# Low half of expert 1's first weight matrix moved from the attention tail to the expert phase, and the early token selection placed later

A Trainium2 kernel in raw Bass, reviewed for correctness before it was run.

## The reference

~~~python
import numpy as np
import jax
import jax.numpy as jnp
def _softmax(x, axis=-1):
    return jax.nn.softmax(x, axis=axis)
def _gelu(x):
    return jax.nn.gelu(x, approximate=True)
def _silu(x):
    return jax.nn.silu(x)
def _sigmoid(x):
    return jax.nn.sigmoid(x)
def _layernorm(x, axis=-1, eps=1e-05):
    m = jnp.mean(x, axis=axis, keepdims=True)
    v = jnp.var(x, axis=axis, keepdims=True)
    return (x - m) / jnp.sqrt(v + eps)
def _scatter_add(tgt, idx, src, axis=0):
    return tgt.at[idx].add(src)
def _segment_sum(src, seg, n):
    return jax.ops.segment_sum(src, seg, n)
kernel_name = 'mk_seq_postln_d1_jaxref_r4_dfec09'
def setup_inputs(seed: int=0):
    np.random.seed(seed)
    _w = jnp.asarray
    def _L0_attn_setup():
        import jax, jax.numpy as jnp
        import numpy as np
        B, T, C = (4, 512, 256)
        NUM_HEADS = 16
        OUT_DIM = 256
        HEAD_DIM = OUT_DIM // NUM_HEADS
        key = jax.random.key(seed)
        kx, kk, kq, kv, kp = jax.random.split(key, 5)
        return {'x': jax.random.normal(kx, (B, T, C), dtype=jnp.float32), 'W_key': jax.random.normal(kk, (OUT_DIM, C), dtype=jnp.float32), 'W_query': jax.random.normal(kq, (OUT_DIM, C), dtype=jnp.float32), 'W_value': jax.random.normal(kv, (OUT_DIM, C), dtype=jnp.float32), 'W_proj': jax.random.normal(kp, (OUT_DIM, OUT_DIM), dtype=jnp.float32)}
    _L0_attn_in = _L0_attn_setup()
    def _L0_ffn_setup():
        import jax, jax.numpy as jnp
        import numpy as np
        DIM = 256
        NUM_EXPERTS = 8
        HIDDEN = 1024
        CAP_FACTOR = 2.0
        B, S = (4, 512)
        key = jax.random.key(seed)
        ks = jax.random.split(key, 6)
        scale_r = 1.0 / np.sqrt(DIM)
        scale_1 = 1.0 / np.sqrt(DIM)
        scale_2 = 1.0 / np.sqrt(HIDDEN)
        return {'x': jax.random.normal(ks[0], (B, S, DIM), dtype=jnp.float32), 'router_w': jax.random.uniform(ks[1], (NUM_EXPERTS, DIM), jnp.float32, -scale_r, scale_r), 'w1': jax.random.uniform(ks[2], (NUM_EXPERTS, DIM, HIDDEN), jnp.float32, -scale_1, scale_1), 'b1': jax.random.uniform(ks[3], (NUM_EXPERTS, HIDDEN), jnp.float32, -scale_1, scale_1), 'w2': jax.random.uniform(ks[4], (NUM_EXPERTS, HIDDEN, DIM), jnp.float32, -scale_2, scale_2), 'b2': jax.random.uniform(ks[5], (NUM_EXPERTS, DIM), jnp.float32, -scale_2, scale_2)}
    _L0_ffn_in = _L0_ffn_setup()
    _d = {'L0_attn_x': _L0_attn_in['x'], 'L0_attn_W_key': _L0_attn_in['W_key'], 'L0_attn_W_query': _L0_attn_in['W_query'], 'L0_attn_W_value': _L0_attn_in['W_value'], 'L0_attn_W_proj': _L0_attn_in['W_proj'], 'L0_ffn_router_w': _L0_ffn_in['router_w'], 'L0_ffn_w1': _L0_ffn_in['w1'], 'L0_ffn_b1': _L0_ffn_in['b1'], 'L0_ffn_w2': _L0_ffn_in['w2'], 'L0_ffn_b2': _L0_ffn_in['b2']}
    _x0 = _d['L0_attn_x']
    _d['L0_attn_x'] = jax.random.normal(jax.random.fold_in(jax.random.key(seed), 1), (8, 512, 256), dtype=_x0.dtype)
    del _x0
    return _d
def reference(L0_attn_x, L0_attn_W_key, L0_attn_W_query, L0_attn_W_value, L0_attn_W_proj, L0_ffn_router_w, L0_ffn_w1, L0_ffn_b1, L0_ffn_w2, L0_ffn_b2):
    def _L0_attn_ref(x, W_key, W_query, W_value, W_proj):
        import jax, jax.numpy as jnp
        import numpy as np
        B, T, C = (4, 512, 256)
        NUM_HEADS = 16
        OUT_DIM = 256
        HEAD_DIM = OUT_DIM // NUM_HEADS
        b, t, c = x.shape
        h, hd = (NUM_HEADS, HEAD_DIM)
        inv_sqrt_c = c ** (-0.5)
        def proj(W):
            return jnp.einsum('btc,oc->bto', x, W).reshape(b, t, h, hd).transpose(0, 2, 1, 3) * inv_sqrt_c
        k = proj(W_key)
        q = proj(W_query)
        v = proj(W_value)
        scores = jnp.einsum('bhqd,bhkd->bhqk', q, k) * hd ** (-0.5)
        causal = jnp.tril(jnp.ones((t, t), dtype=bool))
        scores = jnp.where(causal, scores, -jnp.inf)
        weight = jax.nn.softmax(scores, axis=-1)
        out = jnp.einsum('bhqk,bhkd->bhqd', weight, v)
        out = out.transpose(0, 2, 1, 3).reshape(b, t, h * hd)
        out = jnp.einsum('bto,po->btp', out, W_proj) * W_proj.shape[-1] ** (-0.5)
        return out
    def _L0_ffn_ref(x, router_w, w1, b1, w2, b2):
        import jax, jax.numpy as jnp
        import numpy as np
        DIM = 256
        NUM_EXPERTS = 8
        HIDDEN = 1024
        CAP_FACTOR = 2.0
        B, S = (4, 512)
        Bz, Sz, Dz = x.shape
        E = router_w.shape[0]
        capacity = max(1, int(Sz * CAP_FACTOR / E) + 1)
        scores = jax.nn.softmax(jnp.einsum('bsd,ed->bse', x, router_w), axis=-1)
        scores_t = jnp.swapaxes(scores, 1, 2)
        gate_vals, sel_idx = jax.lax.top_k(scores_t, capacity)
        b_idx = jnp.arange(Bz)[:, None, None]
        tokens = x[b_idx, sel_idx]
        h = jnp.einsum('becd,edh->bech', tokens, w1) + b1[None, :, None, :]
        h = jax.nn.gelu(h, approximate=False)
        y = jnp.einsum('bech,ehd->becd', h, w2) + b2[None, :, None, :]
        gated = y * gate_vals[..., None]
        out = jnp.zeros_like(x).at[b_idx, sel_idx].add(gated)
        return out
    x = L0_attn_x
    x = _layernorm(x + _L0_attn_ref(x, L0_attn_W_key, L0_attn_W_query, L0_attn_W_value, L0_attn_W_proj), axis=-1)
    x = _layernorm(x + _L0_ffn_ref(x, L0_ffn_router_w, L0_ffn_w1, L0_ffn_b1, L0_ffn_w2, L0_ffn_b2), axis=-1)
    return x
_drawn_inputs = setup_inputs
def setup_inputs(seed=0):
    import zlib
    import numpy as np
    out = dict(_drawn_inputs(seed))
    spreads = {}
    factors = {'L0_ffn_b1': 8.0, 'L0_ffn_b2': 8.0}
    for name, (base, spread) in spreads.items():
        noise = np.random.default_rng([zlib.crc32(name.encode()), seed]).standard_normal(out[name].shape)
        drawn = base * np.exp(spread * noise) if base else spread * noise
        out[name] = jnp.asarray(drawn.astype(out[name].dtype))
    for name, factor in factors.items():
        out[name] = (out[name] * factor).astype(out[name].dtype)
    return out
~~~

## The kernel before

This version passed the check below.

Parts that the change does not touch are left out, as marked.

~~~python
import numpy as np
import concourse.bass as bass
from concourse import mybir
from contextlib import ExitStack
F32 = mybir.dt.float32
F32R = mybir.dt.float32r
BF16 = mybir.dt.bfloat16
I32 = mybir.dt.int32
U32 = mybir.dt.uint32
ALU = mybir.AluOpType
ACT = mybir.ActivationFunctionType
AX = mybir.AxisListType
P = 128
B, T, C = 8, 512, 256
H, D = 16, 16
E, HID = 8, 1024
CAP = int(T * 2.0 / E) + 1
KC = C // P
TT = T // P
KH = HID // P
PAIRS = H // 2
GROUPS = H // 4
VW = 32
BIG_NEG = -1.0e30
EPS = 1e-5
S_SCALE = float(C) ** -1 * float(D) ** -0.5
O_SCALE = float(C) ** -0.5 * float(C) ** -0.5
K_PARTS = (0, 0, 1, 1, 0, 2)
Q_PARTS = (0, 1, 0, 1, 2, 0)
BLOCKS = len(K_PARTS) + len(Q_PARTS)
KQ = len(K_PARTS) * D
KM = KQ + 3
ST_UNITS = (((0, 0, 0),), ((0, 1, 0), (0, 3, 384)), ((0, 2, 0), (1, 2, 256)), ((1, 0, 0),), ((1, 1, 0), (1, 3, 384)))
UP = len(ST_UNITS)
ST_AT = {(h, kb): (u, c) for u, unit in enumerate(ST_UNITS) for h, kb, c in unit}
N_UNITS = [(qb, h - heads + 1, heads) for h in range(H) for qb, heads in ((3, 1), (2, 1), (1, 2), (0, 4)) if (h + 1) % heads == 0]
NU = len(N_UNITS)
N_QUARTER = NU // 4
ST_RING, N_RING, PT_RING = 2, 3, 4
STAGES = (
# ... lines 41 to 64 left out
    (3, 0, 'nmcut', 1, 0),
    (2, 9, 'lexp', -1, 0),
    (2, 9, 'x1', -1, 0),
    (3, 0, 'x1', -1, 1),
    (3, 1, 'x1', -1, 2),
    (3, 2, 'x1', -1, 3),
    (3, 2, 'score', -1, 0),
    (3, 4, 'nm', 1, 0),
    (3, 3, 'onorm', 0, 1),
    (3, 5, 'split', 3, 0),
)
SECOND_AT = (
    (1, 3, 'qk', 0),
    (1, 7, 'qk', 1),
    (2, 1, 'qk', 2),
    (2, 5, 'qk', 3),
    (2, 7, 'v', 0),
    (2, 8, 'v', 1),
)
NAT_LEAD = 3
HH = H // 2
HALF = T // 2
B_AT = 64
EARLY = 6
ROUNDS = -(-CAP // 8)
PIECES = 4
CUT_AT = [(B - 1, 12 + 3 * piece) for piece in range(2 * PIECES)]
NEXT_CUT_AT, NEXT_LOW_AT = ((B, 24), (B, 25)), (B, 26)
SCORE_AT = {'lexp': (3, 8), 'score': (3, 9)}
PICK_AT = ((B - 2, 33), (B - 2, 35), (B, 3))
ROUND_AT = [(B - 1, place) for place in (11, 12, 14, 15, 17, 18, 20, 21, 23, 24, 26, 27, 29, 31, 33, 35, 37)]
STARTED = [(-2, stage, n) for stage in ("qk", "v", "stack") for n in range(4)]
STARTED += [(-1, stage, n) for stage in ("qk", "v") for n in range(4)]
STARTED += [(-1, "stack", 0), (-1, "nmcut", 0), (-1, "nm", 0)]
AV_PLACES = (4, 5, 6, 7)
BY_ACT = ("qk", "v", "nm", "ot")
BY_DVE = ("onorm", "proj", "pick", "picked")
def steps():
    for i in range(-3, B + 1):
        for g in range(4):
            nat_b, nat_0 = (4 * i + g + NAT_LEAD) // 4, (4 * i + g + NAT_LEAD) % 4 * N_QUARTER
            for k in range(10):
                if (i, g, k) == (-1, 3, 0):
                    yield "nmcut", 0, 0
                    yield "v", 1, 2
                    yield "v", 1, 3
                    yield "nm", 0, 0
                if 0 <= i < B:
                    yield "st", i, (2 * g) * UP + k
                if 0 <= nat_b < B:
                    for n in range(N_QUARTER * k // 10, N_QUARTER * (k + 1) // 10):
                        yield "nat", nat_b, nat_0 + n
                group = i * GROUPS + g - 1
                if k in AV_PLACES and 0 <= group < B * GROUPS:
                    yield "av", group, AV_PLACES.index(k)
                if (i, g, k) == (-2, 0, 0):
                    for stage, n in (("qk", 0), ("qk", 1), ("stack", 0), ("centre", 0), ("qk", 2), ("qk", 3), ("v", 0), ("v", 1), ("v", 2), ("v", 3)):
                        yield stage, 0, n
                if (i, g, k) == (-1, 2, 0):
                    yield "fold", 0, 0
                for gg, kk, stage, ahead, n in STAGES:
                    if i == B - 1:
                        gg, kk = SCORE_AT.get(stage, (gg, kk))
                    if (gg, kk) == (g, k) and 0 <= i + ahead < B and (i, stage, n) not in STARTED:
                        yield stage, i + ahead, n
                for gg, kk, stage, n in SECOND_AT:
                    if i == -1 and (gg, kk) == (g, k):
                        yield stage, 1, n
                        if (stage, n) == ("qk", 1):
                            yield "stack", 1, 0
                place = 10 * g + k
                if (i, place) == PICK_AT[0]:
                    yield "halved", 0, 0
                if (i, place) == PICK_AT[1]:
                    yield "pick", 0, 0
                if (i, place) in ROUND_AT:
                    yield "round", 0, ROUND_AT.index((i, place))
                if (i, place) in CUT_AT:
                    yield "cut", 0, CUT_AT.index((i, place))
                if (i, place) == (B - 1, 39):
                    yield "load", 1, 0
                if (i, place) in NEXT_CUT_AT:
                    yield "cut", 1, NEXT_CUT_AT.index((i, place))
                if (i, place) == NEXT_LOW_AT:
                    yield "low", 1, 0
                if (i, place) == PICK_AT[2]:
                    yield "picked", 0, 0
                    yield "joined", 0, 0
                    yield "fetch", 0, 0
def numbers(stages):
    return {x: n for n, x in enumerate(x for x in steps() if x[0] in stages)}
def pick_round(nc, link, pool, best, at, r):
    src, eight = pool[r % 2], slice(8 * r, 8 * r + 8)
    link(nc.vector.max(best[:, eight], src[:, :]))
    link(nc.vector.max_index(at[:, eight], best[:, eight], src[:, :]))
    if r + 1 < ROUNDS:
        link(nc.vector.match_replace(pool[(r + 1) % 2][:, :], best[:, eight], src[:, :], -1.0))
def take_halves(nc, halves, scores, seqs):
    n = (seqs.stop - seqs.start) * E
    for half in range(2):
        yield nc.vector.tensor_copy(halves[:, :, half * B_AT:half * B_AT + n],
                                    scores[:, 2 * half:2 * half + 2, seqs, :].rearrange("p t b e -> p t (b e)"))
def put_halves(nc, ps, halves, n, ident):
    for t in range(2):
        ins = nc.tensor.transpose(ps[0:B_AT + n, t * P:(t + 1) * P], halves[:, t, 0:B_AT + n], ident[:, :])
    return ins
def turn_halves(nc, ps, best_f, best, n, ident):
    rows = B_AT + n
    for row, first, last, at in ((P, 0, 1, 0), (1, P, 0, 4 * n + B_AT)):
        for x, begin, col in ((best_f, first, 0), (best, first, n), (best, last, 3 * n), (best_f, last, 2 * n)):
            ins = nc.tensor.transpose(ps[0:row, at + col:at + col + rows], x[:, begin:begin + row], ident[0:rows, 0:rows])
    return ins
def piece_of(part, name, piece):
    if name == "w1":
        return part[:, piece * KC // PIECES, (piece % 2) * HID // 2:(piece % 2 + 1) * HID // 2]
    return part[:, piece * KH // PIECES:(piece + 1) * KH // PIECES, :]
def weight_parts(ahead, name, slot):
    m, n = (KC, HID) if name == "w1" else (KH, C)
    both = ahead[name][:, slot, :].bitcast(F32R).rearrange("p (i m n) -> p i m n", i=2, m=m)
    return both[:, 0, :, :], both[:, 1, :, :]
def attention(nc, block, both, ctx, xt_d, x_d, wqkv_d, wp_d, wpn_d, rw_d, x1_d, acc_d, ident, mirror, halves, scores, chosen, w1_d, w2_d, b1_d, ahead):
    def sb(name, shape, dt):
        return ctx.enter_context(nc.sbuf_tensor(name, shape, dt))
    def pb(name, shape, dt=F32):
        return ctx.enter_context(nc.psum_tensor(name, shape, dt))
    def sem(name):
        return both.enter_context(nc.semaphore(name))
# ... lines 192 to 197 left out
    tri = sb("tri", [P, 4, P], BF16)
    xt = ahead["w1_raw"][:, 0, :].rearrange("p (k n) -> p k n", k=KC)
    qk_f = ahead["w1_raw"][:, 1, :].rearrange("p (a n) -> p a n", a=2)
    w2_flat = ahead["w2_raw"][:, :, :].rearrange("p m c -> p (m c)")
    parts = w2_flat[:, 0:3 * T].bitcast(BF16).rearrange("p (a i n) -> p a i n", a=2, i=3)
    qk_r = w2_flat[:, 3 * T:4 * T]
    xt_hi = sb("xt_hi", [P, KC, T], F32R)
    xt_lo = sb("xt_lo", [P, KC, T], F32R)
    kst = ahead["w1"][0:KM, :, :].bitcast(BF16).rearrange("p a (h n) -> p a h n", h=H)
    qst = ahead["w2"][0:KM, :, :].bitcast(BF16).rearrange("p a (h n) -> p a h n", h=H)
    vaug = sb("vaug", [P, 3, TT, H, VW], F32)
# ... lines 209 to 296 left out
    part_d = nc.dram_tensor("part_d", [2, 2, 3, 2, P, T], BF16).ap()
# ... lines 298 to 306 left out
    def _(sp):
# ... lines 308 to 317 left out
        for stage, b, n in steps():
# ... lines 319 to 336 left out
            elif stage == "stack":
# ... lines 338 to 347 left out
                if (b, n) == (B - 1, 1):
                    sp.wait_ge(x_split, B)
                    sp.wait_ge(qk_rest, 4 * B)
                    sp.dma_start(ahead["b1"][:, :, :], b1_d.rearrange("p (e m) -> p e m", e=E)).then_inc(ahead["b1_in"], 16)
                    sp.dma_start(ahead["w1_raw"][:, :, :], w1_d[0].rearrange("(k p) n -> p k n", p=P)).then_inc(ahead["w1_in"], 16)
                    sp.dma_start(ahead["w2_raw"][:, :, :], w2_d[0].rearrange("(k p) n -> p k n", p=P)).then_inc(ahead["w2_in"], 16)
            elif stage == "picked":
# ... lines 355 to 357 left out
            elif stage == "load":
                sp.wait_ge(ahead["w1_cut"], PIECES)
                sp.dma_start(ahead["w1_raw"][:, :, :], w1_d[1].rearrange("(k p) n -> p k n", p=P)).then_inc(ahead["w1_in"], 16)
                sp.wait_ge(ahead["w2_cut"], PIECES)
                sp.dma_start(ahead["w2_raw"][:, :, :], w2_d[1].rearrange("(k p) n -> p k n", p=P)).then_inc(ahead["w2_in"], 16)
            elif stage == "x1" and n == TT - 1 and b < B - 1:
# ... lines 364 to 367 left out
    def _(pool):
# ... lines 369 to 388 left out
        for stage, b, n in steps():
# ... lines 390 to 397 left out
            elif stage == "qk" and b:
# ... lines 399 to 404 left out
                link(nc.gpsimd.tensor_tensor(parts[:, tile % 2, 1, :], qk_f[:, tile % 2, :], parts[:, tile % 2, 0, :], ALU.subtract))
                nc.gpsimd.tensor_tensor(parts[:, tile % 2, 2, :], qk_r[:, :], parts[:, tile % 2, 1, :], ALU.subtract).then_inc(qk_rest, 1)
            elif stage == "split":
                pool.wait_ge(x_hi, b + 1)
                nc.gpsimd.tensor_tensor(xt_lo[:, :, :], xt[:, :, :], xt_hi[:, :, :].bitcast(F32), ALU.subtract).then_inc(x_split, 1)
                if b == 0:
                    link(nc.gpsimd.memset(vaug[:, :, :, :, D:VW], 0.0))
# ... lines 412 to 416 left out
            elif stage == "rstd":
# ... lines 418 to 422 left out
                link(nc.gpsimd.tensor_tensor(shift[:, :], mv[:, :, 0], rstd[:, :], ALU.mult))
                nc.gpsimd.tensor_tensor(shift[:, :], zero[:, :], shift[:, :], ALU.subtract).then_inc(rstd_ready, 1)
            elif stage == "cut" and b == 0:
                w, piece = n // PIECES, n % PIECES
                name, raw, cut = ("w1", "w2")[w], ahead[("w1_raw", "w2_raw")[w]], ahead[("w1_cut", "w2_cut")[w]]
                hi, lo = weight_parts(ahead, name, 0)
                pool.wait_ge(ahead[("w1_top", "w2_top")[w]], piece + 1)
                nc.gpsimd.tensor_tensor(piece_of(lo, name, piece), piece_of(raw, name, piece),
                                        piece_of(hi, name, piece).bitcast(F32), ALU.subtract).then_inc(cut, 1)
            elif stage == "fetch":
                pool.wait_ge(dve_free, dve_no[("picked", 0, 0)] + 1)
# ... lines 434 to 439 left out
    def _(act):
# ... lines 441 to 450 left out
        for stage, b, n in steps():
# ... lines 452 to 467 left out
            elif stage == "cut" and b == 0:
# ... lines 469 to 472 left out
                hi, _ = weight_parts(ahead, name, 0)
                nc.scalar.activation(piece_of(hi, name, piece), piece_of(raw, name, piece), ACT.Copy).then_inc(ahead[("w1_top", "w2_top")[w]], 1)
            elif stage == "cut":
                act.wait_ge(ahead[("w1_in", "w2_in")[n]], 32)
                act.wait_ge(st_done, B * PAIRS * UP)
                hi, _ = weight_parts(ahead, ("w1", "w2")[n], 1)
                nc.scalar.activation(hi, ahead[("w1_raw", "w2_raw")[n]][:, :, :], ACT.Copy).then_inc(ahead[("w1_top", "w2_top")[n]], PIECES)
            elif stage == "av" and n == 3:
                act.wait_ge(av_done, b + 1)
# ... lines 482 to 521 left out
    def _(dve):
# ... lines 523 to 529 left out
        link(nc.vector.tensor_copy(w_hi[:, :, 0:3 * C], raw))
        nc.vector.tensor_tensor(w_lo[:, :, 0:3 * C], raw, w_hi[:, :, 0:3 * C].bitcast(F32), ALU.subtract).then_inc(w_split, 1)
        def logits(b):
            u = scores[:, :, b, :]
            dve.wait_ge(dve_free, dve_no[("proj", b, TT - 1)] + 1)
            link(nc.vector.tensor_reduce(out=lmax[:, :], in_=u, axis=AX.X, op=ALU.max))
            if b >= 1:
                dve.wait_ge(lexp, b)
            link(nc.vector.tensor_tensor(lg[:, :, :], u, lmax[:, :].unsqueeze(2).to_broadcast([P, TT, E]), ALU.subtract))
            dve.wait_ge(rstd_ready, b + 1)
            nc.vector.tensor_tensor(lg[:, :, :], lg[:, :, :], rstd[:, :].unsqueeze(2).to_broadcast([P, TT, E]), ALU.mult).then_inc(lg_ready, 1)
# ... lines 541 to 546 left out
        for stage, b, n in steps():
# ... lines 548 to 564 left out
            elif stage == "qk" and b == 0:
# ... lines 566 to 569 left out
                if n >= 2:
                    dve.wait_ge(parts_out[n % 2], 48 * (n // 2))
                link(nc.vector.tensor_tensor(qk_r[:, :], qk_f[:, n % 2, :], parts[:, n % 2, 0, :], ALU.subtract))
                link(nc.vector.tensor_tensor(parts[:, n % 2, 1, :], qk_f[:, n % 2, :], parts[:, n % 2, 0, :], ALU.subtract))
                nc.vector.tensor_tensor(parts[:, n % 2, 2, :], qk_r[:, :], parts[:, n % 2, 1, :], ALU.subtract).then_inc(qk_rest, 1)
            elif stage == "centre":
                dve.wait_ge(rw_mean, 2)
                mean = av_ps[:, 0:E].unsqueeze(1).to_broadcast([P, KC, E])
                link(nc.vector.tensor_tensor(rw[:, :, :], rw[:, :, :], mean, ALU.subtract))
                link(nc.vector.tensor_copy(w_hi[:, :, 3 * C:3 * C + E], rw[:, :, :]))
                nc.vector.tensor_tensor(w_lo[:, :, 3 * C:3 * C + E], rw[:, :, :], w_hi[:, :, 3 * C:3 * C + E].bitcast(F32),
                                        ALU.subtract).then_inc(rw_split, 1)
            elif stage == "fold":
                dve.wait_ge(rw_fold, 1)
                nc.vector.tensor_copy(wp[:, :, C:C + E], av_ps[:, 0:KC * E].rearrange("p (k e) -> p k e", k=KC)).then_inc(wp_ready, 1)
            elif stage == "nmcut":
# ... lines 586 to 589 left out
                link(nc.vector.tensor_copy(nm3[:, :, 0, :], mine))
                link(nc.vector.tensor_tensor(nmax_r[:, :, :], mine, nm3[:, :, 0, :], ALU.subtract))
                link(nc.vector.tensor_copy(nm3[:, :, 1, :], nmax_r[:, :, :]))
                nc.vector.tensor_tensor(nm3[:, :, 2, :], nmax_r[:, :, :], nm3[:, :, 1, :], ALU.subtract).then_inc(nm_parts, 1)
            elif stage == "onorm":
                src = ps[:, :].rearrange("p (t j v) -> p t j v", t=TT, j=4)
                link(nc.vector.reciprocal(rden[:, :, :], src[:, :, :, D]))
                if b >= 1 and n == 0:
                    dve.wait_ge(act_ready, act_no[("ot", b - 1, 1)] + 1)
                dst = o_nat[:, :, 4 * D * n:4 * D * (n + 1)].rearrange("p t (j d) -> p t j d", j=4)
                nc.vector.tensor_tensor(dst, src[:, :, :, 0:D], rden[:, :, :].unsqueeze(3).to_broadcast([P, TT, 4, D]), ALU.mult).then_inc(dve_free, 1)
            elif stage == "proj":
                if n == 0:
                    dve.wait_ge(res_in[b % 2], 16 * (b // 2 + 1))
                row, u = res[:, b % 2, n, :], scores[:, n, b, :]
                nc.vector.scalar_tensor_tensor(out=row, in0=ps[:, 0:C], scalar=O_SCALE, in1=row, op0=ALU.mult, op1=ALU.add).then_inc(dve_step, 1)
                made[0] += 1
                nc.vector.scalar_tensor_tensor(out=u, in0=ps[:, C:C + E], scalar=O_SCALE, in1=u,
                                               op0=ALU.mult, op1=ALU.add).then_inc(dve_free, 1)
                dve.wait_ge(dve_step, made[0])
                link(nc.vector.bn_stats(stats[:, n, :], row))
                if n == TT - 1:
                    if b >= 1:
                        dve.wait_ge(rstd_ready, b)
                    for t in range(TT):
                        nc.vector.bn_aggr(mv[:, t, :], stats[:, t, :]).then_inc(dve_step, 1)
                    made[0] += TT
                    dve.wait_ge(dve_step, made[0])
                    nc.vector.tensor_scalar_add(ve[:, :], mv[:, :, 1], EPS).then_inc(var_ready, 1)
            elif stage == "logit" and b < B - 1:
                logits(b)
            elif stage == "low":
                hi, lo = weight_parts(ahead, "w1", 1)
                dve.wait_ge(ahead["w1_top"], 2 * PIECES)
                for piece in range(PIECES):
                    nc.vector.tensor_tensor(piece_of(lo, "w1", piece), piece_of(ahead["w1_raw"], "w1", piece),
                                            piece_of(hi, "w1", piece).bitcast(F32), ALU.subtract).then_inc(ahead["w1_cut"], 1)
            elif stage == "halved":
                dve.wait_ge(bases, 3)
                dve.wait_ge(scored, EARLY)
                for ins in take_halves(nc, halves, scores, slice(0, EARLY)):
                    ins.then_inc(halved, 1)
            elif stage == "pick":
                nc.vector.tensor_copy(row_pool[0][:, :], ps[0:both_halves, 0:HALF]).then_inc(dve_free, 1)
                dve.wait_ge(dve_free, dve_no[(stage, b, n)] + 1)
            elif stage == "round":
                pick_round(nc, link, row_pool, best, best_at, n)
                if n == ROUNDS - 1:
                    nc.vector.tensor_copy(best_f[:, :], best_at[:, :]).then_inc(best_ready, 1)
            elif stage == "picked":
                nc.vector.tensor_copy(sides[:, :], ps[:, 0:4 * early + B_AT]).then_inc(sides_in, 1)
                nc.vector.tensor_copy(ends[:, :], ps[0:1, 4 * early + B_AT:8 * early + 2 * B_AT]).then_inc(sides_in, 1)
            elif stage == "joined":
                ps = stage_bank("picked", b, n)
                second = [ps[:, at * early:(at + 1) * early] for at in range(2)]
                gate = chosen["gate"][:, 0:EARLY, :].rearrange("p b e -> p (b e)")
                dve.wait_ge(sides_in, 2)
                dve.wait_ge(mirrored, 1)
                nc.vector.tensor_tensor(first_side[:, :], sides[:, early:2 * early], second[1], ALU.is_ge).then_inc(dve_step, 1)
                nc.vector.tensor_tensor(gate, sides[:, early:2 * early], second[1], ALU.max).then_inc(dve_step, 1)
                nc.vector.scalar_tensor_tensor(no[:, :], sides[:, 0:early], -float(HALF), second[0], ALU.add, ALU.subtract).then_inc(dve_step, 1)
                made[0] += 3
                dve.wait_ge(dve_step, made[0])
                link(nc.vector.tensor_tensor(no[:, :], no[:, :], first_side[:, :], ALU.mult))
# ... lines 654 to 658 left out
                nc.vector.tensor_tensor(end_gate[:, :], a_by, b_by, ALU.max).then_inc(left_out, 1)
                nc.vector.scalar_tensor_tensor(end_no[:, :], a_no, -float(HALF), b_no, ALU.add, ALU.subtract).then_inc(dve_step, 1)
                made[0] += 2
                dve.wait_ge(dve_step, made[0])
# ... lines 663 to 667 left out
    def _(pe):
        pe.wait_ge(w_split, 1)
        for stage, b, n in steps():
            if stage in BY_ACT + BY_DVE:
# ... lines 672 to 675 left out
                elif turn_no[(stage, b, n)] >= 2:
                    before = banked[turn_no[(stage, b, n)] - 2]
                    if before[0] in BY_ACT:
                        pe.wait_ge(act_free, act_no[before] + 1)
                    else:
                        pe.wait_ge(dve_free, dve_no[before] + 1)
            if stage == "st":
# ... lines 683 to 710 left out
            elif stage == "av":
                seq, group = b // GROUPS, b % GROUPS
                if n == 0:
                    pe.wait_ge(masked, (2 * b + 2) * UP)
                    if b:
                        pe.wait_ge(av_out, b)
                    else:
                        pe.wait_ge(wp_ready, 1)
                    if group == 0:
# ... lines 720 to 799 left out
LEFT = B
CHUNKS = ((0, 1, 2), (3, 4, 5), (6, 7, LEFT))
NC = len(CHUNKS)
LATE = B - EARLY
JOBS = [(0, 0), (0, 1), (1, 0), (1, 1), (0, 2), (1, 2)] + [(e, c) for e in range(2, E - 1) for c in range(NC)]
JOBS += [(E - 1, c) for c in (2, 0, 1)]
NQ = len(JOBS)
H_RING, Y_RING, TOK_RING, G_RING = 3, 2, 3, 3
TURN_AT, FETCH_AT = 6, 5
LO_BY_POOL = 2
PICKED_AT, JOINED_AT = (2, 1), (2, 2)
ROWS_AT, LAST_ROWS_AT = (-1, 3), (-1, 3)
ROUNDS_IN = (3, 8, 6)
DOWN_AT = (2, 5, 8)
SHORT_DOWN_AT = (0, 1, 3)
def reach(tile):
    return EARLY * T if tile < EARLY else B * T
def rows_of(tile):
    return B if tile == LEFT else P
def job(q):
    e, c = JOBS[q]
    return e, CHUNKS[c], sum(rows_of(j) for j in CHUNKS[c])
FIRST_JOB = {e: min(q for q in range(NQ) if JOBS[q][0] == e) for e in range(E)}
LAST_JOB = {e: max(q for q in range(NQ) if JOBS[q][0] == e) for e in range(E)}
ON_CHIP = CHUNKS[JOBS[NQ - 1][1]]
FINISH = [((NQ - 2, 0), "load", 6), ((NQ - 2, 1), "load", 7), ((NQ - 2, 2), "norm", 6), ((NQ - 2, 4), "norm", 7)]
FINISH += [((NQ - 2, 8), "load", b) for b in (0, 1, 2) + ON_CHIP]
FINISH += [((NQ - 2, 8), "norm", 0), ((NQ - 2, 9), "norm", 1), ((NQ - 1, 4), "norm", 2)]
ON_CHIP_AT = [((NQ - 3, 1), "place", 0)] + [((NQ - 2, 2 + 2 * n), "spot", b) for n, b in enumerate(ON_CHIP)]
ON_CHIP_AT += [((NQ - 1, 7), "spread", ON_CHIP[0]), ((NQ - 1, 7), "norm", ON_CHIP[0])]
ON_CHIP_AT += [((NQ - 1, 8), stage, b) for b in ON_CHIP[1:] for stage in ("spread", "norm")]
NORMS = [b for _, stage, b in FINISH + ON_CHIP_AT if stage == "norm"]
FIN_NO = {b: n for n, b in enumerate(NORMS)}
FIN_OWN = 4
def low_at(stage, e, piece):
    if e == 1:
        return -1, 4 + piece
    q, m = cut_at("cut1" if stage == "low1" else "cut2", e)
    m += (2 if stage == "low1" else 3) + piece
    return q + m // (KH + 2), m % (KH + 2)
def cut_at(stage, e):
    if stage == "cut1":
        return FIRST_JOB[e] - 2, 1
    return max(FIRST_JOB[e] - 2, LAST_JOB[e - 2] + 1 if e >= 2 else 0), 4
def expert_steps():
    rounds = 0
    yield "turn", 0, 0
    yield "lastlog", 0, 0
    for q in range(-1, NQ):
        for m in range(KH + 2):
# ... lines 850 to 853 left out
            if (q, m) == LAST_ROWS_AT:
                yield "lastrows", 0, 0
            for e in range(2, E):
                for stage in ("cut1", "cut2"):
                    if (q, m) == cut_at(stage, e):
                        yield stage, e, 0
            if q + 1 < len(ROUNDS_IN) and (m + 1) * ROUNDS_IN[q + 1] // (KH + 1) > m * ROUNDS_IN[q + 1] // (KH + 1):
                yield "round", 0, rounds
                rounds += 1
            for at, stage, b in FINISH:
                if (q, m) == at:
                    yield stage, b, 0
            if (q, m) == PICKED_AT:
                yield "picked", 0, 0
            if (q, m) == JOINED_AT:
                yield "joined", 0, 0
            if m == (1 if q < 0 else TURN_AT + 2 if q + 2 == LAST_JOB[0] else TURN_AT) and q + 2 < NQ:
                yield "turn", q + 2, 0
            if m == FETCH_AT and TOK_RING <= q + 3 < NQ:
                yield "fetch", q + 3, 0
            down_at = SHORT_DOWN_AT if q == NQ - 2 else DOWN_AT
            if q >= 0 and m in down_at:
                yield "down", q, down_at.index(m)
            for at, stage, b in ON_CHIP_AT:
                if (q, m) == at:
                    yield stage, b, 0
            for e in range(1, E):
                for stage in ("low1", "low2") if e > 1 else ("low2",):
                    for piece in range(PIECES):
                        if (q, m) == low_at(stage, e, piece):
                            yield stage, e, piece
def adds_before():
    out = {}
    for q, (e, c) in enumerate(JOBS):
        for j in CHUNKS[c]:
            out[q, j] = {}
            for x in range(B + 1) if j == LEFT else (j, LEFT):
                adders = [JOBS[qq][0] for qq in range(q) if x in CHUNKS[JOBS[qq][1]]]
                out[q, j][x] = max([n + 1 for n, adder in enumerate(adders) if adder != e], default=0)
    return out
ADDS = adds_before()
def experts(nc, block, both, ctx, seen, x1_d, acc_d, w1_d, w2_d, b2_d, out_d, ident, mirror, halves, scores, chosen, ahead):
    def sb(name, shape, dt):
        return ctx.enter_context(nc.sbuf_tensor(name, shape, dt))
    def sem(name):
        return both.enter_context(nc.semaphore(name))
    late = LATE * E
    tok_no, gate, left_f, left_gate = (chosen[n] for n in ("tok_no", "gate", "left_f", "left_gate"))
    both_halves = B_AT + late
    row_pool = [sb(f"late_pool{n}", [both_halves, HALF], F32) for n in range(2)]
    best = sb("late_best", [both_halves, 8 * ROUNDS], F32)
    best_at = sb("late_best_at", [both_halves, 8 * ROUNDS], U32)
    best_f = sb("late_best_f", [both_halves, 8 * ROUNDS], F32)
    sides = sb("late_sides", [P, 4 * late + B_AT], F32)
    ends = sb("late_ends", [1, 4 * late + B_AT], F32)
# ... lines 909 to 917 left out
    b2 = sb("b2", [P, E, C], F32)
    w1_raw, w2_raw = ahead["w1_raw"], ahead["w2_raw"]
    w1_hi, w1_lo = zip(*(weight_parts(ahead, "w1", slot) for slot in range(2)))
    w2_hi, w2_lo = zip(*(weight_parts(ahead, "w2", slot) for slot in range(2)))
    tok = [ahead["tok0"], ahead["tok1"]] + [sb(f"tok{n}", [P, 3, C], F32) for n in range(2, TOK_RING)]
    tt_hi = sb("tt_hi", [P, TOK_RING, KC, 3 * P], F32R)
# ... lines 924 to 929 left out
    fin = [fin_own[:, n, :, :] for n in range(FIN_OWN)]
    for raw in (w1_raw[:, :, :].rearrange("p k n -> p (k n)"), w2_raw[:, :, :].rearrange("p m n -> p (m n)")):
        fin += [raw[:, n * TT * C:(n + 1) * TT * C].rearrange("p (t n) -> p t n", t=TT) for n in range(2)]
    stats2 = sb("stats2", [P, TT, 6], F32)
# ... lines 934 to 938 left out
    shift2 = sb("shift2", [P, B, TT], F32)
    place = sb("place", [P, T], F32)
    spot_no = sb("spot_no", [P, len(ON_CHIP)], F32)
    spots = [buf[:, :, :].rearrange("p a c -> p (a c)")[:, 0:T] for buf in tok]
    tp_ps = [ctx.enter_context(nc.psum_tensor(f"tp_ps{n}", [P, T], F32)) for n in range(KC)]
    h_ps = [ctx.enter_context(nc.psum_tensor(f"h_ps{n}", [P, T], F32)) for n in range(H_RING)]
    y_ps = [ctx.enter_context(nc.psum_tensor(f"y_ps{n}", [P, T], F32)) for n in range(Y_RING)]
    pick_ps = ctx.enter_context(nc.psum_tensor("pick_ps", [P, T], F32))
# ... lines 947 to 960 left out
    w1_in, w2_in = ahead["w1_in"], ahead["w2_in"]
    w1_top, w2_top = ahead["w1_top"], ahead["w2_top"]
    w1_cut, w2_cut = ahead["w1_cut"], ahead["w2_cut"]
    tok_in = [ahead["tok_in0"], ahead["tok_in1"]] + [sem(f"tok_in{n}") for n in range(2, TOK_RING)]
    tp_done = sem("tp_done")
# ... lines 966 to 981 left out
    def _(sp):
        def load_w1(e):
            sp.wait_ge(w1_cut, PIECES * e)
            sp.dma_start(w1_raw[:, :, :], w1_d[e].rearrange("(k p) n -> p k n", p=P)).then_inc(w1_in, 16)
        def load_w2(e):
            sp.wait_ge(w2_cut, PIECES * e)
            sp.dma_start(w2_raw[:, :, :], w2_d[e].rearrange("(k p) n -> p k n", p=P)).then_inc(w2_in, 16)
        sp.dma_start(b2[:, :, :], b2_d.rearrange("e c -> (e c)").rearrange("(o n) -> o n", o=1).to_broadcast([P, E * C])).then_inc(b2_in, 16)
        load_w1(2)
        for stage, q, n in expert_steps():
# ... lines 992 to 997 left out
            elif stage == "load":
                at = FIN_NO[q]
                sp.wait_ge(added[q], 16 * (E - 1 if q in ON_CHIP else E))
                sp.wait_ge(added[LEFT], 16 * E)
                if at >= FIN_OWN:
                    sp.wait_ge(w1_cut, PIECES * E)
                    sp.wait_ge(w2_cut, PIECES * E)
                sp.dma_start(fin[at], acc_d[q * T:(q + 1) * T, :].rearrange("(t p) n -> p t n", p=P)).then_inc(fin_in[at], 16)
            elif stage == "joined":
# ... lines 1007 to 1016 left out
    def _(pool):
# ... lines 1018 to 1034 left out
        for stage, q, n in expert_steps():
            if stage == "fetch":
                gather(q)
            elif stage == "up" and q < LO_BY_POOL:
# ... lines 1039 to 1043 left out
                nc.gpsimd.tensor_tensor(h_lo[:, q % 2, n, 0:cols], g[:, at % G_RING, 0:cols],
                                        h_hi[:, q % 2, n, 0:cols].bitcast(F32), ALU.subtract).then_inc(g_lo, 1)
            elif stage == "place":
                nc.gpsimd.iota(place[:, :].bitcast(I32), pattern=[[1, T]], base=0, channel_multiplier=0).then_inc(placed, 1)
            elif stage == "down" and q < NQ - 1:
                e, tiles, _ = job(q)
# ... lines 1050 to 1064 left out
    def _(act):
        for stage, q, n in expert_steps():
# ... lines 1067 to 1087 left out
            elif stage in ("cut1", "cut2"):
# ... lines 1089 to 1093 left out
                act.wait_ge(came, 16 * (q + 1))
                nc.scalar.activation(hi[q % 2], raw[:, :, :], ACT.Copy).then_inc(done, PIECES)
            elif stage == "lastlog":
                seen["exponentials"](B - 1)
# ... lines 1098 to 1112 left out
    def _(dve):
# ... lines 1114 to 1118 left out
        for stage, q, n in expert_steps():
            if stage == "turn":
                _, _, cols = job(q)
                for k in range(KC):
                    dve.wait_ge(tp_hi, KC * q + k + 1)
                    nc.vector.tensor_tensor(tt_lo[:, q % TOK_RING, k, 0:cols], tp_ps[k][:, 0:cols],
                                            tt_hi[:, q % TOK_RING, k, 0:cols].bitcast(F32), ALU.subtract).then_inc(tp_lo, 1)
            elif stage == "lastlog":
                seen["logits"](B - 1)
# ... lines 1128 to 1162 left out
            elif stage in ("low1", "low2"):
                name, raw, hi, lo, top, done = (("w1", w1_raw, w1_hi, w1_lo, w1_top, w1_cut) if stage == "low1" else
                                                ("w2", w2_raw, w2_hi, w2_lo, w2_top, w2_cut))
                dve.wait_ge(top, PIECES * (q + 1))
                nc.vector.tensor_tensor(piece_of(lo[q % 2], name, n), piece_of(raw, name, n),
                                        piece_of(hi[q % 2], name, n).bitcast(F32), ALU.subtract).then_inc(done, 1)
            elif stage == "up" and q >= LO_BY_POOL:
                _, _, cols = job(q)
# ... lines 1171 to 1176 left out
                nc.vector.tensor_tensor(h_lo[:, q % 2, n, 0:cols], g[:, at % G_RING, 0:cols],
                                        h_hi[:, q % 2, n, 0:cols].bitcast(F32), ALU.subtract).then_inc(g_lo, 1)
            elif stage == "down":
                e, tiles, _ = job(q)
# ... lines 1181 to 1193 left out
            elif stage == "spot":
# ... lines 1195 to 1199 left out
                link(nc.vector.tensor_scalar_add(spot_no[:, n:n + 1], tok_no[:, q, e:e + 1], -float(q * T)))
                nc.vector.tensor_scalar(spots[n], place[:, :], spot_no[:, n:n + 1], gate[:, q, e:e + 1], ALU.is_equal, ALU.mult).then_inc(spotted, 1)
            elif stage == "spread" and q != ON_CHIP[-1]:
                n, at = ON_CHIP.index(q), FIN_NO[q]
# ... lines 1204 to 1226 left out
    def _(pe):
        for stage, q, n in expert_steps():
# ... lines 1229 to 1251 left out
            elif stage == "up":
                at = KH * q + n
                if n == 0:
                    pe.wait_ge(tp_hi, KC * (q + 1))
                    pe.wait_ge(tp_lo, KC * (q + 1))
                    pe.wait_ge(w1_cut, PIECES * (e + 1))
                if at >= H_RING:
                    pe.wait_ge(g_done, at - H_RING + 1)
# ... lines 1260 to 1265 left out
            elif stage == "down":
                at, rows = 3 * q + n, rows_of(tiles[n])
                if n == 0:
                    pe.wait_ge(w2_cut, PIECES * (e + 1))
                    if q < NQ - 2:
                        pe.wait_ge(g_hi, KH * (q + 1))
# ... lines 1272 to 1300 left out
def build(nc, xt_d, x_d, wqkv_d, wp_d, wpn_d, rw_d, w1_d, b1_d, w2_d, b2_d, out_d):
    x1_d = nc.dram_tensor("x1", [B * T, C], F32).ap()
    acc_d = nc.dram_tensor("acc", [B * T, C], F32).ap()
    with ExitStack() as both:
        def sb(name, shape, dt):
            return both.enter_context(nc.sbuf_tensor(name, shape, dt))
# ... lines 1307 to 1316 left out
        ahead = {
# ... lines 1318 to 1324 left out
            "b1_in": both.enter_context(nc.semaphore("b1_in")),
            "w1_top": both.enter_context(nc.semaphore("w1_top")),
            "w2_top": both.enter_context(nc.semaphore("w2_top")),
            "w1_cut": both.enter_context(nc.semaphore("w1_cut")),
            "w2_cut": both.enter_context(nc.semaphore("w2_cut")),
            "w1_in": both.enter_context(nc.semaphore("w1_in")),
            "w2_in": both.enter_context(nc.semaphore("w2_in")),
            "tok_in0": both.enter_context(nc.semaphore("tok_in0")),
            "tok_in1": both.enter_context(nc.semaphore("tok_in1")),
# ... lines 1334 to 1339 left out
def kernel(L0_attn_x, L0_attn_W_key, L0_attn_W_query, L0_attn_W_value, L0_attn_W_proj,
# ... lines 1341 to 1359 left out
    args = [nc.dram_tensor(n, a.shape, mybir.dt.from_np(a.dtype), kind="ExternalInput").ap() for n, a in arrays.items()]
    out = nc.dram_tensor("out_0", (B * T, C), F32, kind="ExternalOutput").ap()
# ... lines 1362 to 1365 left out
~~~

## The change

The attention tail carries two pieces of VectorE work that are not urgent. The low part of expert 1's `w1` is now computed in the expert phase beside the low part of its `w2`, using the existing `low1` code at `low_at` step (-1, 4 + piece). The merge of the early picks (`picked`, `joined`, `fetch`) moves from place 3 to place 7 of the last attention pass. VectorE and TensorE should then finish the last sequence's attention with fewer interruptions.

~~~diff
--- before.py
+++ after.py
@@ -88,11 +88,11 @@
 EARLY = 6
 ROUNDS = -(-CAP // 8)
 PIECES = 4
 CUT_AT = [(B - 1, 12 + 3 * piece) for piece in range(2 * PIECES)]
-NEXT_CUT_AT, NEXT_LOW_AT = ((B, 24), (B, 25)), (B, 26)
+NEXT_CUT_AT = ((B, 24), (B, 25))
 SCORE_AT = {'lexp': (3, 8), 'score': (3, 9)}
-PICK_AT = ((B - 2, 33), (B - 2, 35), (B, 3))
+PICK_AT = ((B - 2, 33), (B - 2, 35), (B, 7))
 ROUND_AT = [(B - 1, place) for place in (11, 12, 14, 15, 17, 18, 20, 21, 23, 24, 26, 27, 29, 31, 33, 35, 37)]
 STARTED = [(-2, stage, n) for stage in ("qk", "v", "stack") for n in range(4)]
 STARTED += [(-1, stage, n) for stage in ("qk", "v") for n in range(4)]
 STARTED += [(-1, "stack", 0), (-1, "nmcut", 0), (-1, "nm", 0)]
@@ -144,10 +144,8 @@
                 if (i, place) == (B - 1, 39):
                     yield "load", 1, 0
                 if (i, place) in NEXT_CUT_AT:
                     yield "cut", 1, NEXT_CUT_AT.index((i, place))
-                if (i, place) == NEXT_LOW_AT:
-                    yield "low", 1, 0
                 if (i, place) == PICK_AT[2]:
                     yield "picked", 0, 0
                     yield "joined", 0, 0
                     yield "fetch", 0, 0
@@ -617,14 +615,8 @@
                     dve.wait_ge(dve_step, made[0])
                     nc.vector.tensor_scalar_add(ve[:, :], mv[:, :, 1], EPS).then_inc(var_ready, 1)
             elif stage == "logit" and b < B - 1:
                 logits(b)
-            elif stage == "low":
-                hi, lo = weight_parts(ahead, "w1", 1)
-                dve.wait_ge(ahead["w1_top"], 2 * PIECES)
-                for piece in range(PIECES):
-                    nc.vector.tensor_tensor(piece_of(lo, "w1", piece), piece_of(ahead["w1_raw"], "w1", piece),
-                                            piece_of(hi, "w1", piece).bitcast(F32), ALU.subtract).then_inc(ahead["w1_cut"], 1)
             elif stage == "halved":
                 dve.wait_ge(bases, 3)
                 dve.wait_ge(scored, EARLY)
                 for ins in take_halves(nc, halves, scores, slice(0, EARLY)):
@@ -877,9 +869,9 @@
             for at, stage, b in ON_CHIP_AT:
                 if (q, m) == at:
                     yield stage, b, 0
             for e in range(1, E):
-                for stage in ("low1", "low2") if e > 1 else ("low2",):
+                for stage in ("low1", "low2"):
                     for piece in range(PIECES):
                         if (q, m) == low_at(stage, e, piece):
                             yield stage, e, piece
 def adds_before():
~~~

## The check

The check is the build for the chip, then a run in the instruction-level simulator with its race detector on. The run must end, and the outputs must be finite and agree with the reference within bounds. The ways it can end:

A. it passes
B. a data race: two accesses to the same memory (SBUF, PSUM or DRAM) that nothing orders, a PSUM bank conflict among them
C. a semaphore race: a wait that different increments can meet, or an increment or clear that is not ordered with a wait and can change what the wait sees
D. deadlock or hang: instructions wait on each other for ever, whether the build finds the cycle, the simulator stops, or the run times out
E. NaN or inf turns up in an output or on the way
F. wrong values: finite, but they differ from the reference by more than the check allows
G. a read of memory that was never written or still holds another tile's data, or an access out of bounds
H. the build refuses the kernel: no space, an operand or instruction that the hardware rules do not allow, or a check of the builder such as low-precision accumulation
I. the chip stops the program with an error

## The review, before the run

**Arithmetic of the moved work: safe.** The removed branch waited for `w1_top` at `2 * PIECES` = 8. The `low1` branch waits `PIECES * (q + 1)` = 8 for q = 1. It uses the same `w1_raw`, slot 1 and `piece_of`, and each of its four increments goes to `w1_cut`.

**Aliasing: safe.** Slot 1 of `ahead["w1"]` also holds `kst`. ScalarE writes the high part only after `act.wait_ge(st_done, B * PAIRS * UP)`, and `w1_top` reaches 8 only after that.

**`w1_cut` totals: safe.** Before, it was 4 (Pool) + 4 (`low`) + 24 (experts 2 to 7) = 32. Now it is 4 + 28 = 32, which matches `PIECES * E` in SP's `load` stage. TensorE's `PIECES * (e + 1)` asks for 4 at job 0 and 8 at job 2. VectorE cannot increment before Pool's four: `w1_top` at 8 needs `w1_in` at 32, and SP issues that load after `w1_cut` reaches 4.

**`PICK_AT` move: looks safe.** `dve_no` comes from `numbers()` over the same generator. TensorE's bank guard is `banked[turn_no - 2]`, so it follows the new order. `picked`, `joined` and `fetch` stay adjacent, and Pool still waits `dve_no[("picked", 0, 0)] + 1`. All engines walk one order, and `av` for the last group merely comes earlier.

**Deadlock at the head of SP.** SP runs `load_w1(2)` before its loop, and this waits for `w1_cut` 8. That count was reached in attention; it is now reached at (-1, 7) on VectorE. Before that point VectorE does `turn` 0 and 1, `lastlog` and round 0. Jobs 0 and 1 use early sequences gathered in attention, and `b1` was loaded there too. Nothing visible needs SP's later work, so this seems to be a delay only. The bodies of `rows` and `lastrows` are not shown, so some doubt remains.

**Least trusted: SP's expert loop and the standalone `load_w1(2)`.** The old generator skipped `low1` for e = 1, and SP issued `load_w1(2)` by hand. There is no matching `load_w2(2)` before the loop. Something in the loop must therefore issue it, and the natural trigger is the last piece of `low2` for q = 1, calling `load_w2(q + 1)`. By symmetry `low1` would call `load_w1(q + 1)`. The handwritten call then existed exactly because `low1` for e = 1 was absent.

The change yields `low1` for e = 1 again but keeps the handwritten call. If the omitted lines have that trigger, expert 2's `w1` is loaded twice:

- First load: waits for 8, writes `w1_raw`, takes `w1_in` from 32 to 48.
- Second load, at (-1, 7): its wait for 8 already holds. It writes all of `w1_raw` again with nothing waiting on the first, and takes `w1_in` to 64.

The Trainium skill's DMA page says two DMAs on one queue are not ordered in their writes; only a completion wait orders them. The two writes therefore race. `cut1` for expert 2 waits only for 16 * 3 = 48, so its read is not ordered after the second write. `cut1` for expert 3 waits for 64, which the duplicate can supply before expert 3's data lands. The bytes of the duplicate equal the first load's, but the detector judges order, not values.

If the loop instead triggers on `cut1`/`cut2`, which start at e = 2, the version passes. The missing `load_w2(2)` argues against that.

**Shapes, dtypes, numerics, space:** unchanged expressions, no new buffer. An uninitialised read is unlikely because `lo` slot 1 is still written before TensorE's wait for 8.

Chances: A 0.38, B 0.42, C 0.07, D 0.08, E 0.01, F 0.02, G 0.01, H 0.01, I 0.00.

Forecast: B

## The result

The version failed with a data race.

~~~text
RaceCondition: Single-core race (core 0)
WRITE(w1_raw) without proper synchronization with prior op WRITE(w1_raw) that updates w1_in to 48, but this WRITE only waited on w1_in >= 32. Both are SDMA packets (numbered per (queue, engine) ring, over the whole run, in the order their producers registered them): prior is packets on HWDGE queue of SP (qSPDynamicHW) engines 0,1,2,3,4,5,6,7,8,9,10,11,12,13,14,15 (#324 on engine 0); current is packets on HWDGE queue of SP (qSPDynamicHW) engines 0,1,2,3,4,5,6,7,8,9,10,11,12,13,14,15 (#327 on engine 0): same ring (engine 0), but no packet from #324 up to (not including) #327 carries DMB or WB, a [cut]
Prior Instruction I-8015 :  SP DMACopy wait:S[w1_cut]>=8 out=[dt.float32@w1_raw_set:[[2048, 128], [1024, 2], [1, 1024]]] in=[dt.float32@in_w1_set+524288:[[1024, 128], [131072, 2], [1, 1024]]] queue=qSPDynamicHW mode=Copy oob_is_err=True cce_op=AluOpType.bypass single_packet=False ant_dge_precooked=True  update:S[w1_in]+=16
Current Instruction I-8020 :  SP DMACopy wait:S[w1_cut]>=8 out=[dt.float32@w1_raw_set:[[2048, 128], [1024, 2], [1, 1024]]] in=[dt.float32@in_w1_set+524288:[[1024, 128], [131072, 2], [1, 1024]]] queue=qSPDynamicHW mode=Copy oob_is_err=True cce_op=AluOpType.bypass single_packet=False ant_dge_precooked=True  update:S[w1_in]+=16
~~~

## The repair

A later version passed the same check. Against the failing version:

~~~diff
--- before.py
+++ after.py
@@ -973,19 +973,18 @@
     @block.sync
     def _(sp):
         def load_w1(e):
             sp.wait_ge(w1_cut, PIECES * e)
             sp.dma_start(w1_raw[:, :, :], w1_d[e].rearrange("(k p) n -> p k n", p=P)).then_inc(w1_in, 16)
         def load_w2(e):
             sp.wait_ge(w2_cut, PIECES * e)
             sp.dma_start(w2_raw[:, :, :], w2_d[e].rearrange("(k p) n -> p k n", p=P)).then_inc(w2_in, 16)
         sp.dma_start(b2[:, :, :], b2_d.rearrange("e c -> (e c)").rearrange("(o n) -> o n", o=1).to_broadcast([P, E * C])).then_inc(b2_in, 16)
-        load_w1(2)
         for stage, q, n in expert_steps():
             if stage == "lastrows":
                 seen["store_rows"](B - 1)
             elif stage == "low1" and n == PIECES - 1 and q + 1 < E:
                 load_w1(q + 1)
             elif stage == "low2" and n == PIECES - 1 and q + 1 < E:
                 load_w2(q + 1)
             elif stage == "load":
                 at = FIN_NO[q]
~~~

## Why

The change lets `low1` be yielded for expert 1. It replaces `for stage in ("low1", "low2") if e > 1 else ("low2",):` with `for stage in ("low1", "low2"):`. VectorE is not the only consumer of that step. The repair's context lines show that SP's expert loop also has a branch on it: `elif stage == "low1" and n == PIECES - 1 and q + 1 < E:` calls `load_w1(q + 1)`.

In the version before, the step first occurred for e = 2. The loop's first load of `w1` was therefore `load_w1(3)`, and expert 2's load was written by hand before the loop as `load_w1(2)`. The change kept that call. At step (-1, 7), which is `low_at("low1", 1, 3)`, the loop now calls `load_w1(2)` a second time.

The message matches the counts:

- Expert 0's load takes `w1_in` to 16, and expert 1's load in SP's `load` stage takes it to 32.
- The first `load_w1(2)` takes it to 48. This is the prior instruction, I-8015.
- Both printed instructions wait for `w1_cut>=8` and both read at element offset 524288, which is 2 * 256 * 1024, the start of expert 2.
- The wait for `w1_cut` at 8 says that expert 1's cut is done. ScalarE's cut waited for `w1_in` at 32, so 32 is all that the second write knows. Nothing made it wait for 48.

`load_w1` waits for the readers of the previous expert's bytes. It does not itself wait on `w1_in`; with one load per expert it need not, because those readers waited for the load before it. With two loads behind the same threshold, that wait holds for both at once. The tool adds that both copies share a ring and that no packet from the first up to the second carries a barrier.

The duplicate also shifts every later count. The version before has eight loads of `w1`, which bring `w1_in` to 128: two in attention, one by hand, and five from the loop for experts 3 to 7. The failing version has nine, which would bring it to 144. Expert 3's `cut1` waits for 64. Two loads of expert 2 already give 64, so that wait would no longer prove that expert 3's weights had arrived. The run stopped before this could show.

The repair deletes one line, the `load_w1(2)` before the loop. The loop's call at (-1, 7) is then the only load of expert 2. There are eight loads again, and each threshold of 16 * (q + 1) stands for its own expert. This is a cure and not a silencing: the extra transfer and the extra 16 are both gone.

A side effect is that SP reaches `lastrows` at (-1, 3) without first waiting for `w1_cut` at 8.

The move of `PICK_AT` to (B, 7), and the removal of `NEXT_LOW_AT` and the `low` branch, are untouched by the repair. They remain in the version that passed, so they are not part of the fault. Deleting the line is also the smallest change.

The evidence does not settle whether the failing version had anything else wrong after this point. Since both copies were registered on the ring, SP was not stuck for ever at its first `w1_cut` wait.

## On a chip

The two loads write the same bytes, so their order against each other would not by itself change values, but while both are in flight they share `w1_in`. Engines that finish the duplicate early could bring it to 48 before the first load has fully landed, and expert 2's `cut1` could then read stale bytes; that cut comes more than four jobs after the loads, so timing may hide this. The surplus 16 on `w1_in` is dangerous later too: expert 3's `cut1` could pass before its data landed, though the code issues that load about two and a half jobs earlier, so timing may hide it as well. This rests on the code and on the Trainium skill's DMA page, which says that a shared engine or queue does not order two DMAs, that only the full completion count shows that data has landed, and that two DMAs in flight on one semaphore can fill each other's count; no chip run is shown.

## The review in hindsight

The review was right, and for the right reason. The deciding step was the asymmetry "There is no matching `load_w2(2)` before the loop." From it the review inferred that the loop issues loads on the last piece of `low2`, that `low1` would do the same by symmetry, and that the handwritten `load_w1(2)` stood in for the step that e = 1 used to lack. The repair's context lines confirm that trigger exactly.

The counts it gave, 32 to 48 and then 64, agree with the message, which prints 32, 48 and a second increment of 16. So does its remark that the wait for 8 already holds for the second load. It also saw that the duplicate weakens `cut1` for expert 3.

The 0.38 kept for a pass reflected that the loop's trigger was not visible. One small slip does not affect the forecast: by `ROUNDS_IN`, rounds fall at m = 2 and m = 5 of q = -1, so VectorE does rounds 0 and 1 before (-1, 7), not round 0 alone.

## What to carry to other kernels

When a shared schedule generator starts to yield a step that it used to skip, find every engine that branches on that step, not only the one whose work is being moved. Look for handwritten calls before the loop that stood in for the skipped trip, and remove them in the same edit. Count the DMAs on each load semaphore over the whole kernel before and after: an extra 16 weakens every later wait for a fixed count on that semaphore. A wait on readers that were done before the first load was issued says nothing about that load; check that the second load is ordered after the first load's completion.
